# A change to a kernel

A Trainium2 kernel in raw Bass for eight cores. Each change is traced through the code before it is run; then its result is given, and at the end why.

## The inputs

From the reference program:

~~~python
kernel_name = 'mk_sandwich_d2_jaxref_1024_3e81e3'
~~~

The reference program's inputs, by name, type and shape, before any split over the cores:

~~~text
L0_attn_x: float32 [8, 4096, 1024]
L0_attn_gamma: float32 [1024]
L0_attn_w_qkv: float32 [3072, 1024]
L0_attn_w_out: float32 [1024, 1024]
L0_ffn_rhs: float32 [1024, 1024]
L1_attn_gamma: float32 [1024]
L1_attn_w_qkv: float32 [3072, 1024]
L1_attn_w_out: float32 [1024, 1024]
L1_ffn_qweights: int32 [6, 1024, 1024]
L1_ffn_scales: float32 [6, 1024, 64]
L1_ffn_biases: float32 [6, 1024]
L1_ffn_lora_a: float32 [6, 32, 1024]
L1_ffn_lora_b: float32 [6, 1024, 32]
L1_ffn_ln_gamma: float32 [3, 1024]
L1_ffn_ln_beta: float32 [3, 1024]
~~~

## The kernel

This version passes the check below. Parts that the changes do not touch are left out, as marked.

~~~python
from collections import namedtuple
import numpy as np
import ml_dtypes
import concourse.bass as bass
import concourse.mybir as mybir
from concourse.bass_utils import run_bass_kernel_spmd
F32 = mybir.dt.float32
BF16 = mybir.dt.bfloat16
I32 = mybir.dt.int32
AF = mybir.ActivationFunctionType
ALU = mybir.AluOpType
AX = mybir.AxisListType
# ... lines 13 to 17 left out
H = 8
NF = D // 128
SCALE = float(128) ** -0.5
MAGIC = 12582912.0
EPS = 1e-5
LAG = 4
RF = 8
NSLOT = 72 * H
def q_first(qt):
    return qt * (qt + 1)
SCORE, VALUE = [], []
for _h in range(H):
    for _qt in range(NQ):
        _full = [(_h, _qt, "F", k) for k in range(2 * _qt)]
        _diag = [(_h, _qt, "D", k) for k in range(2)]
        SCORE += _diag + _full
        VALUE += _full + _diag
QEND = {72 * h + q_first(qt + 1) - 1: 8 * h + qt for h in range(H) for qt in range(NQ)}
BATCHES = [qt // 2 + 1 for qt in range(NQ)]
def batch_of(h, qt, j):
    return 20 * h + sum(BATCHES[:qt]) + j // 4
def f_index(h, qt, k):
    return 56 * h + qt * (qt - 1) + k
# ... lines 41 to 50 stand in the diff
def side_groups(l, h):
# ... lines 52 to 60 stand in the diff
    if l == 1 and h < 7:
        more = [("W", 14 * h + k) for k in range(14) if 14 * h + k < 96]
# ... lines 63 to 69 stand in the diff
    return merged + more[len(early):]
# ... lines 71 to 104 stand in the diff
GROUP, BEGIN, END = {}, {}, {}
# ... lines 106 to 112 stand in the diff
            END[_l, _s // 72, _k, _a] = _s
GROUPS = [SIDE0[0] + PLAN[0][1], SIDE0[1] + PLAN[1][1]]
RING_AT = {}
RING_S, RING_L = {}, {}
for _n, (_s, _k, _a) in enumerate(RING):
    RING_AT.setdefault(_s, []).append((_n, _k, _a))
    (RING_S if _k == "S" else RING_L)[_a] = _n
def head_groups(l, h):
    return max([SIDE0[l]] + [GROUP[k] + 1 for k in GROUP if k[0] == l and k[1] <= h])
HEAD_GROUPS = {(l, h): head_groups(l, h) for l in range(2) for h in range(H)}
def units_of(l, h):
    gh = 8 * l + h
    out = []
    if l == 1 and h == 0:
        out += [("A", 0), ("B", 0)]
    if gh + 2 < 16:
        out += [("q", gh + 2), ("k", gh + 2)]
        if gh % 2 == 0 and gh < 12:
            out += [("v", 2 * (gh // 2 + 2)), ("v", 2 * (gh // 2 + 2) + 1)]
    if l == 1 and 0 <= h < 5:
        out += [("A", h + 1), ("B", h + 1)]
    return out
def unit_slots(l, h):
# ... lines 136 to 138 left out
    return [1 + 10 * n if k not in "AB" else {"A": 49, "B": 59}[k] for n, (k, _) in enumerate(us)]
FRONT = [("q", 0), ("k", 0), ("v", 0), ("v", 1), ("q", 1), ("k", 1), ("v", 2), ("v", 3)]
UNIT0, _n = {}, len(FRONT)
for _l in range(2):
    for _h in range(H):
        UNIT0[_l, _h] = _n
        _n += len(units_of(_l, _h))
# ... lines 146 to 151 left out
class Mem:
    def __init__(self, nc):
# ... lines 154 to 159 left out
        self.ones32 = C("ones32", [128, 32], BF16)
# ... lines 161 to 176 left out
        self.rsc = C("rsc", [128, 8], F32)
        self.ra = C("ra", [128, 4], F32)
        self.wsum = C("wsum", [128, 4], F32)
        for n in ("ss1 sd1 r1 sx1 ss2 nm2 tm2 v2 sd2 am r2 a2 ra2 iv il e3 sz ssz nm3 tm3 v3 sd3 r3 "
                  "sx2 ss4 nm4 tm4 cm cf").split():
            self.put_stat(n)
        self.v4 = C("v4", [128, 2, 8], F32)
        self.s4 = C("s4", [128, 2, 8], F32)
        self.shift = C("shift", [128, 32], F32)
        self.region("X", 4096)
        self.region("XN", 65536)
        self.region("V", 32768)
        self.region("KQ", 32768)
        self.region("WQ", 16384)
        self.region("WK", 73728)
        assert self.off <= nc.sbuf_top, (self.off, nc.sbuf_top)
        P = self.put
        self.junk = P("junk", [128, 1024], BF16, "X", 0)
        self.xnT = P("xnT", [128, 8, 4096], BF16, "XN", 0)
        self.v = [P(f"v{i}", [128, 32, 256], BF16, "V", 16384 * i) for i in range(2)]
        self.kT = [P(f"kT{i}", [128, 4096], BF16, "KQ", 16384 * i) for i in range(2)]
        self.qT = [P(f"qT{i}", [128, 4096], BF16, "KQ", 16384 * i + 8192) for i in range(2)]
        self.wqk = [P(f"wqk{i}", [128, 2, 8, 128], BF16, "WQ", 4096 * i) for i in range(2)]
# ... lines 200 to 206 stand in the diff
        self.lr = [P(f"lr{i}", [128, 512], F32, "WK", 40448 + 2048 * i) for i in range(2)]
        self.hi = [P(f"hi{i}", [128, 512], BF16, "WK", 44544 + 1024 * i) for i in range(2)]
        self.ot = [P(f"ot{i}", [128, 512], BF16, "WK", 46592 + 1024 * i) for i in range(2)]
        FO = 49152
        self.wout = P("wout", [128, 8, 1024], BF16, "WK", FO)
        self.rst = P("rst", [128, 1024], F32, "WK", FO + 16384)
        self.rqb = P("rqb", [128, 1024], BF16, "WK", FO + 20480)
        self.rev = P("rev", [128, 8, 128], BF16, "WK", FO + 22528)
        self.qw = [P(f"qw{i}", [128, 1024], I32, "WK", FO + 4096 * i) for i in range(2)]
        self.sc = [P(f"sc{i}", [128, 1024], F32, "WK", FO + 8192 + 4096 * i) for i in range(2)]
        self.wf = P("wf", [128, 1024], F32, "WK", FO + 16384)
        self.wb = [P(f"wb{i}", [128, 1024], BF16, "WK", FO + 20480 + 2048 * i) for i in range(2)]
        self.xp = [P(f"xp{i}", [128, 1024], F32, *(("V", 16384 + 4096 * i) if i < 4 else ("KQ", 4096 * i)))
                   for i in range(8)]
        self.bst = [P(f"bst{i}", [128, 1024], F32, "WK", FO + 4096 * i) for i in range(3)]
        self.x1 = [P(f"x1_{i}", [128, 1024], F32, *(("V", 16384 + 4096 * i) if i < 4 else ("WK", 4096 * (i - 4))))
                   for i in range(8)]
        self.qrhs = P("qrhs", [128, 8, 1024], BF16, "KQ", 16384)
        self.z = [P(f"z{i}", [128, 1024], F32, "WK", 16384 + 4096 * i) for i in range(2)]
        self.c = [P(f"c{i}", [128, 1024], F32, "WK", 24576 + 4096 * i) for i in range(2)]
        self.ao = [P(f"ao{i}", [128, 8, 256], BF16, "WK", 32768 + 4096 * i) for i in range(2)]
        self.rsb = P("rsb", [128, 1024], F32, "WK", 40960)
        self.qb = [P(f"qb{i}", [128, 1024], BF16, "WK", 45056 + 2048 * i) for i in range(2)]
        self.qTt = [P(f"qTt{i}", [128, 8, 128], BF16, "WK", FO + 16384 + 2048 * i) for i in range(2)]
        self.xn = [P(f"xn{i}", [128, 1024], BF16, "WK", FO + 20480 + 2048 * i) for i in range(2)]
        self.x3 = [P(f"x3_{i}", [128, 1024], F32, "WK", 16384 + 4096 * i if i < 4 else FO + 4096 * i)
# ... lines 233 to 235 left out
        at = [("KQ", 0), ("KQ", 8192), ("KQ", 16384), ("KQ", 24576), ("WQ", 0), ("WQ", 8192), ("WK", 0), ("WK", 8192)]
        self.hT = [P(f"hT{i}", [128, 8, 512], BF16, *at[i]) for i in range(8)]
        self.yS = [P(f"yS{i}", [128, 8, 512], BF16, "WK", 16384 + 8192 * i) for i in range(2)]
        self.sqb = [P(f"sqb{i}", [128, 512], BF16, "WK", 32768 + 1024 * i) for i in range(4)]
        self.rs = [P(f"rs{i}", [128, 512], F32, "WK", 36864 + 2048 * i) for i in range(2)]
        self.lnt = P("lnt", [128, 512], F32, "WK", 40960)
        self.bbc = P("bbc", [128, 1024], F32, "WK", 43008)
        self.zf = [P(f"zf{i}", [128, 1024], F32, "WK", FO + 4096 * i) for i in range(4)]
        self.xf = [P(f"xf{i}", [128, 1024], F32, "WK", FO + 16384 + 4096 * i) for i in range(2)]
        self.ps = nc.alloc_psum_tensor("ps", [128, 8, 512], F32)
# ... lines 246 to 248 left out
        self.off += (nbytes + 31) & ~31
        return t
    def put_stat(self, name):
        self.base[name] = self.new("st_" + name, [128, 8], F32)
    def st(self, name, a, n=1):
        return self.base[name][:, a % 8:a % 8 + n]
    def region(self, name, nbytes):
        self.size[name] = (self.off, nbytes)
        self.off += nbytes
    def put(self, name, shape, dtype, region, sub):
        nbytes = int(np.prod(shape[1:])) * (2 if dtype == BF16 else 4)
        off, size = self.size[region]
        assert sub + nbytes <= size, (name, sub, nbytes, size)
        return self.nc.alloc_sbuf_tensor_at(name, shape, dtype, offset=off + sub)
    def bank(self, b):
        return self.ps[:, b, :]
    def pair(self, b):
        return self.ps[:, b:b + 2, :].rearrange("p a b -> p (a b)")
    def turned(self, b):
        return self.ps[:, b, :].bitcast(BF16)
    def res(self, st, t):
        if st == 2:
            return self.x3[t % 5][:]
# ... lines 272 to 278 stand in the diff
    "zm zs zr x1 f2 g1 g2 cn iv pt pq tp te ym zk l2 m1 m2 "
    "x2 o2 q1 q2 q3 xn up ue qm qe "
    "Wd0 Wd1 Wd2 Wd3 Wd4 Wd5 bbd yy ae de ysq yst yln yrs yu yg fm2 fz fsq fv fln fr ft fi fx xf0 xf1 out0 out1"
).split()
Sems = namedtuple("Sems", SEMS)
def semaphores(nc):
    return Sems(**{n: nc.alloc_semaphore(n) for n in SEMS})
def need(e, sem, v):
    if v > 0:
        e.wait_ge(sem, v)
def at(inst, sem, v):
    if v > 0:
        inst._wait_ge(sem, v)
    return inst
class Chain:
    def __init__(self, sem, n=0):
        self.sem, self.n = sem, n
    def __call__(self, inst):
        at(inst, self.sem, self.n).then_inc(self.sem)
        self.n += 1
        return inst
    def last(self, inst, sem):
        return at(inst, self.sem, self.n).then_inc(sem)
class Squares:
    def __init__(self, junk):
        self.junk, self.prev = junk, None
    def __call__(self, e, src, out, sem, n):
        inst = e.activation(self.junk[:], src, AF.Square, accum_out=out)
# ... lines 307 to 323 left out
def attention_done(e, S, l):
    e.wait_ge(S.sm, NRING * (l + 1))
    e.wait_ge(S.ex, NRING * (l + 1))
    e.wait_ge(S.rn, 64 * (l + 1))
    e.wait_ge(S.mk, 128 * (l + 1))
    e.wait_ge(S.fe, GROUPS[l])
    e.wait_ge(S.on, 64 * (l + 1))
    e.wait_ge(S.woc, 8 * (l + 1))
    e.wait_ge(S.od0, 512 * (l + 1))
    e.wait_ge(S.od1, 512 * (l + 1))
# ... lines 334 to 339 left out
def projection_done(e, S):
    e.wait_ge(S.up, 96)
    for n, s in enumerate((S.xo0, S.xo1, S.xo2, S.xo3, S.xo4)):
# ... lines 343 to 345 left out
def load_unit(e, M, S, io, n, unit):
    kind, a = unit
    need(e, S.wk, n)
    if kind in "AB":
# ... lines 350 to 375 left out
def sync_attn(e, M, S, io, l):
    od, fq, fs, fo = (S.od0, S.od1), (S.fq0, S.fq1), (S.fs0, S.fs1), (S.fo0, S.fo1)
    heads = io[f"ao{l}"]
    for i in range(NSLOT + 4):
        h, s = min(i // 72, H - 1), i - 72 * min(i // 72, H - 1)
        for n, at_slot in enumerate(unit_slots(l, h)):
            if s == at_slot:
                load_unit(e, M, S, io, UNIT0[l, h] + n, units_of(l, h)[n])
        if l == 0 and h == 6:
            for r in range(8):
                if s == max(0, BEGIN[0, 6, "R", r] - 432 - 14):
                    need(e, S.rr, r)
                    e.dma_start(out=M.rst[:], in_=io["rhsT"][tile_rows(r), :]).then_inc(S.rl, 16)
                if s == END[0, 6, "R", r] - 432 + 1:
                    e.wait_ge(S.fe, GROUP[0, 6, "R", r] + 1)
# ... lines 391 to 396 left out
        if l == 1 and h < 7:
            for b in range(48):
                u = (1, (2 * b) // 14, "W", 2 * b)
                if i == BEGIN[u] - 10:
                    need(e, S.fp, b - 1)
# ... lines 402 to 409 left out
        if h == 7 and s % 8 == 0 and s < 64:
# ... lines 411 to 414 left out
            need(e, S.woc, 8 * l + s // 8)
            e.wait_ge(S.rr, 8)
            e.dma_start(out=M.rst[:], in_=io[f"woutT{l}"][tile_rows(s // 8), :]).then_inc(S.wol, 16)
        if l == 1 and h == 7 and s in (12, 20, 28, 36):
            n = (s - 12) // 8
            e.wait_ge(S.fm, HEAD_GROUPS[1, 6])
            e.dma_start(out=M.W[n][:], in_=io["wfold"][n].rearrange("(a p) o -> p a o", p=128)).then_inc(
                (S.Wd0, S.Wd1, S.Wd2, S.Wd3)[n], 16)
        if i - 3 in QEND:
            hq = QEND[i - 3]
            e.wait_ge(S.on, 64 * l + hq + 1)
            e.dma_start(out=heads[hq // 8, :, 512 * (hq % 8):512 * (hq % 8) + 512], in_=M.ot[hq % 2][:]).then_inc(od[hq % 2], 16)
def load_heads(e, M, S, io, l, R):
    n = 16 * l + R
    need(e, S.zm, 2 * (n - 1))
# ... lines 430 to 486 left out
def sync_last(e, M, S, io):
    xf, out = (S.xf0, S.xf1), (S.out0, S.out1)
    projection_done(e, S)
    def load(n):
        need(e, out[n % 2], 16 * (n // 2))
# ... lines 492 to 514 left out
def mm(e, out, lhs, rhs, start, stop):
    return e.matmul(out, lhs, rhs, start=start, stop=stop, skip_group_check=True)
def pe_turn(e, M, S, n, src):
    need(e, S.ue, n - 1)
    e.wait_ge(S.xn, n + 1)
    for j in range(NF):
        inst = e.transpose(M.turned(4 + n % 2)[:, 128 * j:128 * j + 128], src[:, 128 * j:128 * j + 128], M.ident[:])
    inst.then_inc(S.up)
def pe_first_head(e, M, S, st, C, x):
    n = 32 * st + 4 * C + x
    bank = M.bank(6 + n % 2)
# ... lines 526 to 528 left out
    need(e, S.qe, n - 1)
    if x < 2:
        for j in range(NF):
            inst = mm(e, bank, M.wqk[0][:, 1 - x, j, :], M.xnT[:, j, 512 * C:512 * C + 512], j == 0, j == NF - 1)
    else:
        for i in range(2):
            t = 4 * C + 2 * (x - 2) + i
            for j in range(NF):
                inst = mm(e, bank[:, 256 * i:256 * i + 256], M.xnT[:, j, tile_rows(t)], M.wv[0][:, j, :], j == 0, j == NF - 1)
    inst.then_inc(S.qm)
def pe_first(e, M, S):
    for R in range(18):
        if R < 16:
            for n in (2 * R, 2 * R + 1):
                pe_turn(e, M, S, n, M.xn[n % 2])
        if R >= 2 and R % 2 == 0:
            pe_first_head(e, M, S, 0, (R - 2) // 2, 0)
            pe_first_head(e, M, S, 0, (R - 2) // 2, 1)
        elif R >= 3:
            pe_first_head(e, M, S, 0, (R - 3) // 2, 2)
            pe_first_head(e, M, S, 0, (R - 3) // 2, 3)
def pe_bound(e, M, S, gh, g, kind, a, m):
    if m == 0:
# ... lines 552 to 558 stand in the diff
        e.wait_ge(S.gx, gh + 1)
        e.transpose(M.ps[0:2, 7, 0:128], M.kq2[:], M.idf[:]).then_inc(S.fm)
    else:
        e.wait_ge(S.gy, gh + 1)
        for c in range(4):
            inst = mm(e, M.ps[32 * c:32 * c + 32, 7, 0:2], M.ones2[:], M.dg[:], True, True)
        inst.then_inc(S.fm)
def pe_side(e, M, S, l, h, g, kind, a, m):
    gh, b = 8 * l + h + 1, (h + 1) % 2
    bank = M.bank(7)
    if kind in "NG":
        pe_bound(e, M, S, gh, g, kind, a, m)
        return
    if m == 0:
        need(e, S.fe, g)
        if kind in "KQ" and a == 0:
            e.wait_ge(S.wk, unit_end(gh - 2))
    if kind in "KQ":
        inst = mm(e, bank, M.wqk[gh % 2][:, 1 if kind == "K" else 0, m, :], M.xnT[:, m, 512 * a:512 * a + 512], m == 0, m == 7)
    elif kind == "V":
        t = 2 * a + m // 8
        inst = mm(e, bank[:, 256 * (m // 8):256 * (m // 8) + 256], M.xnT[:, m % 8, tile_rows(t)],
                  M.wv[(h // 2 + 1) % 2][:, m % 8, :], m % 8 == 0, m % 8 == 7)
    elif kind == "R":
        if m == 0:
            e.wait_ge(S.rr, a + 1)
        inst = e.transpose(M.turned(7)[:, 128 * m:128 * m + 128], M.rqb[:, 128 * m:128 * m + 128], M.ident[:])
    else:
        i, j, half = a // 16, a % 16 // 2, a % 2
        if a % 16 == 0:
            e.wait_ge(S.wk, LOW_DONE[i])
        inst = mm(e, bank, M.la[i % 2][:, tile_rows(j)], M.lb[i % 2][:, 512 * half:512 * half + 512], True, True)
    if m == SIZE[kind] - 1:
        inst.then_inc(S.fm)
def pe_ring(e, M, S, l, pos, kind, arg):
    n = NRING * l + pos
    b = 2 * (n % 2)
    need(e, S.ex, n - 1)
    if kind == "L":
        e.wait_ge(S.tt, 64 * l + arg + 1)
        mm(e, M.bank(b), M.mean128[:], M.hi[arg % 2][:], True, True).then_inc(S.sm)
        return
    h, qt, form, k = SCORE[arg]
    if arg % 72 == 0 and h > 0:
        e.wait_ge(S.fe, GROUP[l, h - 1, "Q", 7] + 1)
    kT, qT = M.kT[h % 2], M.qT[h % 2]
    q0 = 512 * qt
    if form == "F":
        for i in range(2):
            inst = mm(e, M.bank(b + i), kT[:, tile_rows(2 * k + i)], qT[:, q0:q0 + 512], True, True)
    elif k == 0:
        mm(e, M.bank(b), kT[:, tile_rows(4 * qt)], qT[:, q0:q0 + 512], True, True)
        inst = mm(e, M.bank(b + 1)[:, 0:384], kT[:, tile_rows(4 * qt + 1)], qT[:, q0 + 128:q0 + 512], True, True)
    else:
        mm(e, M.bank(b)[:, 0:256], kT[:, tile_rows(4 * qt + 2)], qT[:, q0 + 256:q0 + 512], True, True)
        inst = mm(e, M.bank(b)[:, 256:384], kT[:, tile_rows(4 * qt + 3)], qT[:, q0 + 384:q0 + 512], True, True)
    inst.then_inc(S.sm)
def parts(M, step):
    h, qt, form, k = step
    if form == "F":
        p = M.pf[f_index(h, qt, k) % RF]
        return [(2 * k + i, p[:, 512 * i:512 * i + 512], 0) for i in range(2)]
    p = M.pd[(8 * h + qt) % 3] if h >= 0 else None
    if k == 0:
        return [(4 * qt, p[:, 0:512], 0), (4 * qt + 1, p[:, 512:896], 128)]
    return [(4 * qt + 2, p[:, 896:1152], 256), (4 * qt + 3, p[:, 1152:1280], 384)]
def pe_values(e, M, S, l, i):
    h, qt, form, k = VALUE[i]
    hq = 64 * l + 8 * h + qt
    first = i == 72 * h + q_first(qt)
    last = i == 72 * h + q_first(qt + 1) - 1
    if i % 144 == 0 and h > 0:
        e.wait_ge(S.fe, GROUP[l, h - 1, "V", 15] + 1)
    if form == "F":
# ... lines 633 to 640 stand in the diff
                  first and c == 0, last and c == 1)
    if last:
        inst.then_inc(S.sv)
def pe_sums(e, M, S, l, i):
    h, qt, form, k = VALUE[i]
    j = i - 72 * h - q_first(qt)
    steps = range(i - j % 4, i + 1)
    if j < 4:
        need(e, S.tt, 64 * l + 8 * h + qt)
        if qt == 0:
            for c in range(4):
                mm(e, M.ps[32 * c:32 * c + 32, 6, :], M.zeros32[:], M.kT[h % 2][:, 0:512], True, False)
    for n, s in enumerate(steps):
        for c, (kc, p, off) in enumerate(parts(M, VALUE[s])):
            x = 2 * n + c
            inst = mm(e, M.ps[32 * (x % 4):32 * (x % 4) + 32, 6, off:512], M.ones32[:], p,
                      j < 4 and x < 4 and qt > 0, i in QEND and x >= 2 * len(steps) - 4)
    inst.then_inc(S.su)
def pe_attn(e, M, S, l):
    for n, (kind, a) in enumerate((("N", 0), ("N", 1), ("N", 2), ("N", 3), ("G", 1), ("G", 2))):
        for m in range(SIZE[kind]):
# ... lines 662 to 675 stand in the diff
def pe_project(e, M, S, l, t):
    n = 32 * l + t
    b = 0 if l == 0 else 2 * (t % 2)
    behind = 1 if l == 0 else 2
    if t >= behind:
        e.wait_ge(S.x1, n - behind + 1)
        e.wait_ge(S.zs, n - behind + 1)
    e.wait_ge((S.ap0, S.ap1)[t // 2 % 2], 16 * (8 * l + t // 4 + 1))
    ao = M.ao[t // 2 % 2]
    for half in range(2):
        for j in range(NF):
            inst = mm(e, M.bank(b + half), ao[:, j, 128 * (t % 2):128 * (t % 2) + 128],
                      M.wout[:, j, 512 * half:512 * half + 512], j == 0, j == NF - 1)
    inst.then_inc(S.zm)
def pe_between(e, M, S):
    def first_head(R, part):
        if R >= 5 and R % 2 == 1:
            pe_first_head(e, M, S, 1, (R - 5) // 2, part)
        elif R >= 6:
            pe_first_head(e, M, S, 1, (R - 6) // 2, 2 + part)
    def quantised(t):
        need(e, S.te, t - 1)
        need(e, S.ue, 32 + t - 3 if t >= 4 else 0)
# ... lines 699 to 702 left out
    def f0(t):
        e.wait_ge(S.te, t + 1)
        need(e, S.zk, t)
        if t == 0:
            e.wait_ge(S.qld, 32)
        for half in range(2):
            for j in range(NF):
                inst = mm(e, M.bank(2 + half), M.qTt[t % 2][:, j, :], M.qrhs[:, j, 512 * half:512 * half + 512], j == 0, j == NF - 1)
        inst.then_inc(S.ym)
    for R in range(21):
# ... lines 713 to 722 left out
        if 3 <= R < 19:
            for t in (2 * R - 6, 2 * R - 5):
                need(e, S.te, min(t + 3, 32))
# ... lines 726 to 749 left out
Y_OWNER = []
# ... lines 751 to 755 left out
def pe_last(e, M, S):
    def stats(m, oc):
        e.wait_ge(S.ysq, 8 * m + oc + 1)
        if oc == 0:
            need(e, S.yln, m)
        mm(e, M.bank(7), M.mean128[:], M.sqb[oc % 4][:], oc == 0, oc == 7).then_inc(S.yst)
    W = (S.Wd0, S.Wd1, S.Wd2, S.Wd3, S.Wd4, S.Wd5)
# ... lines 763 to 765 left out
    for n in range(48):
        g, s, k = last_item(n)
        behind = last_item(n - 1)[2] % 2 == 0 if n else False
        before = first_ordinal(n - 1) if behind else 0
# ... lines 770 to 774 left out
        for oc in range(8):
            if k < 5:
                y = y_groups(n) + oc
                if y >= 3:
                    first, count = Y_OWNER[y - 3]
                    e.wait_ge(S.ae if first else S.de, count)
                src = M.hT[g] if k % 2 == 0 else M.yS[s]
                for j in range(NF):
                    inst = mm(e, M.bank(4 + y % 3), M.W[k][:, j, tile_rows(oc)], src[:, j, :], j == 0, j == NF - 1)
                inst.then_inc(S.yy)
            else:
                tile, half = 4 * g + oc // 2, oc % 2
                if half == 0:
                    need(e, S.fz, tile - 1)
                out = M.bank(2 * (tile % 2) + half)
                for j in range(NF):
                    mm(e, out, M.yS[s][:, j, tile_rows(oc // 2)], M.W[k][:, j, 512 * half:512 * half + 512], j == 0, False)
                for j in range(4):
                    inst = mm(e, out[:, tile_rows(j)], M.hT[g][:, 4 * half + j, tile_rows(oc // 2)], M.ident[:], False, j == 3)
# ... lines 794 to 813 left out
def act_first_head(e, M, S, st, C, x):
    n = 32 * st + 4 * C + x
    e.wait_ge(S.qm, n + 1)
    bank = M.bank(6 + n % 2)
    if x < 2:
        dst = (M.kT[0], M.qT[0])[x][:, 512 * C:512 * C + 512]
        e.activation(dst, bank, AF.Copy).then_inc(S.qe)
    else:
        dst = M.v[0][:, 4 * C + 2 * x - 4:4 * C + 2 * x - 2, :].rearrange("p a b -> p (a b)")
        e.activation(dst, bank, AF.Copy).then_inc(S.qe)
# ... lines 824 to 846 left out
def act_attn(e, M, S, l):
    e.preload_act_table_set("natural_log_exp_and_others")
    for pos, (_, kind, arg) in enumerate(RING):
        n = NRING * l + pos
        b = 2 * (n % 2)
        if kind == "L":
            hq = 64 * l + arg
            need(e, S.on, hq - 1)
            e.activation(M.lr[hq % 2][:], M.bank(b), AF.Ln, scale=64.0)._wait_ge(S.sm, n + 1).then_inc(S.ex)
            e.activation(M.lr[hq % 2][:], M.lr[hq % 2][:], AF.Exp, scale=-1.0)._wait_ge(S.ex, n + 1).then_inc(S.rn)
            continue
        h, qt, form, k = SCORE[arg]
        bias = M.negM[:, 8 * l + h:8 * l + h + 1]
        if arg % 72 == 0:
            e.wait_ge(S.ng, 8 * l + h + 1)
        if form == "F":
            f = f_index(h, qt, k)
            if f >= RF:
                e.wait_ge(S.su, 160 * l + F_BATCH[f - RF] + 1)
            e.activation(M.pf[f % RF][:], M.pair(b), AF.Exp, bias=bias, scale=SCALE)._wait_ge(S.sm, n + 1).then_inc(S.ex)
            continue
        hq = 8 * h + qt
        if hq >= 3:
            e.wait_ge(S.su, 160 * l + Q_BATCH[hq - 3] + 1)
        src, dst = (M.pair(b)[:, 0:896], M.pd[hq % 3][:, 0:896]) if k == 0 else (M.bank(b)[:, 0:384], M.pd[hq % 3][:, 896:1280])
        e.activation(dst, src, AF.Exp, bias=bias, scale=SCALE)._wait_ge(S.sm, n + 1).then_inc(S.ex)
# ... lines 873 to 878 left out
def act_between(e, M, S, squares):
# ... lines 880 to 891 left out
    for R in range(21):
# ... lines 893 to 895 left out
        if 2 <= R < 18:
            for t in (a - 4, a - 3):
                e.wait_ge(S.tp, t + 1)
                need(e, S.ym, t - 1)
# ... lines 900 to 917 left out
        if R < 16:
            for t in (a, a + 1):
                need(e, S.pq, t - 1)
# ... lines 921 to 938 left out
def act_last(e, M, S, squares):
    def root(m):
        e.wait_ge(S.yst, 8 * m + 8)
        need(e, S.yrs, m)
        e.preload_act_table_set("natural_log_exp_and_others")
        e.activation(M.lnt[:], M.bank(7), AF.Ln, bias=M.eps[:]).then_inc(S.yln)
        need(e, S.yu, 8 * m - 8)
# ... lines 946 to 966 left out
    for n in range(49):
# ... lines 968 to 970 left out
        for oc in range(8):
            if k in (0, 2, 4):
                y = y_groups(n) + oc
                e.wait_ge(S.yy, y + 1)
                e.activation(M.yS[s][:, oc, :], M.bank(4 + y % 3), AF.Identity, bias=M.bcol[:, k, oc:oc + 1]).then_inc(S.ae)
# ... lines 976 to 989 left out
def dve_program(e, M, S):
    for t, x in ((M.ones32, 1.0), (M.zeros32, 0.0), (M.mean128, 1.0 / D), (M.ones2, 1.0), (M.eps, EPS)):
# ... lines 992 to 995 left out
    own = Chain(S.dv)
# ... lines 997 to 1006 left out
def dve_unit(e, M, S, own, n, unit):
    kind, a = unit
    e.wait_ge(S.wl, 16 * (n + 1))
    if kind in "AB":
        src = M.stage[0:32, :, :].rearrange("p a b -> p (a b)")
        dst = (M.la if kind == "A" else M.lb)[a % 2]
        if a >= 2:
            e.wait_ge(S.fm, GROUP[1, (16 * a - 17) // 14, "W", 16 * a - 17] + 1)
        e.tensor_copy(dst[0:32, :], src).then_inc(S.wk)
# ... lines 1016 to 1023 left out
def dve_turned(e, M, S, st, n):
    e.wait_ge(S.up, n + 1)
    t = n % 32
    src = M.turned(4 + n % 2).rearrange("p (a b) -> p a b", a=8)
# ... lines 1028 to 1031 left out
    e.tensor_copy(dst, src).then_inc(S.ue)
# ... lines 1033 to 1050 left out
def dve_first(e, M, S, own):
    xd = (S.xd0, S.xd1, S.xd2, S.xd3, S.xd4, S.xd5, S.xd6, S.xd7)
    def sums(R):
        for t in (2 * R, 2 * R + 1):
            e.wait_ge(xd[t % 8], 16 * (t // 8 + 1))
            e.reduce_sum(M.st("sx2", t), M.xp[t % 8][:], axis=AX.X).then_inc(S.x2)
    sums(0)
    for R in range(17):
        if R < 16:
            dve_spread(e, M, S, own, 0, R, (S.x2, 2 * R + 2))
        if R >= 1:
            dve_turned(e, M, S, 0, 2 * R - 2)
            dve_turned(e, M, S, 0, 2 * R - 1)
        if R + 1 < 16:
            sums(R + 1)
        if R < 16:
            dve_coefficients(e, M, S, own, 0, R)
        if R < 8:
            dve_unit(e, M, S, own, R, FRONT[R])
        if R in (8, 9, 10):
            n = R - 8
            e.wait_ge((S.bd0, S.bd1, S.bd2)[n], 16)
            own(e.reduce_sum(M.bsum[:, n:n + 1], M.bst[n][:], axis=AX.X))
            own(e.tensor_scalar(M.bsum[:, n:n + 1], M.bsum[:, n:n + 1], -1.0 / D, None, ALU.mult))
# ... lines 1075 to 1087 stand in the diff
        e.reduce_max(M.kq4[:, a:a + 1], M.bank(7), axis=AX.X).then_inc(S.fe)
        if a == 3:
            e.wait_ge(S.fe, g + 1)
            e.tensor_tensor(M.kq2[:], M.kq4[:, 0:4:2], M.kq4[:, 1:4:2], ALU.max).then_inc(S.gx)
    elif a == 1:
        e.reduce_max(M.m2[:], M.ps[0:2, 7, 0:128], axis=AX.X).then_inc(S.fe)
        e.wait_ge(S.fe, g + 1)
        e.tensor_scalar(M.dg[:], M.idf[0:2, 0:2], M.m2[:], None, ALU.mult).then_inc(S.gy)
    else:
        e.reduce_sum(M.gm[:], M.ps[:, 7, 0:2], axis=AX.X).then_inc(S.fe)
        e.wait_ge(S.fe, g + 1)
        e.tensor_scalar(M.negM[:, gh:gh + 1], M.gm[:], -0.5 * SCALE, None, ALU.mult).then_inc(S.ng)
def dve_side(e, M, S, own, l, h, kind, a):
    g = GROUP[l, h, kind, a]
    gh, b = 8 * l + h + 1, (h + 1) % 2
    if kind in "NG":
        dve_bound(e, M, S, own, l, gh, kind, a, g)
        return
    e.wait_ge(S.fm, g + 1)
    if kind in "KQ":
        dst = (M.kT if kind == "K" else M.qT)[b][:, 512 * a:512 * a + 512]
        e.tensor_copy(dst, M.bank(7)).then_inc(S.fe)
    elif kind == "V":
        dst = M.v[(h // 2 + 1) % 2][:, 2 * a:2 * a + 2, :].rearrange("p a b -> p (a b)")
        e.tensor_copy(dst, M.bank(7)).then_inc(S.fe)
    elif kind == "R":
        need(e, S.rw, 16 * a)
# ... lines 1115 to 1117 left out
def dve_product(e, M, S, own, b):
    e.wait_ge((S.fq0, S.fq1)[b % 2], 16 * (b // 2 + 1))
    e.wait_ge((S.fs0, S.fs1)[b % 2], 128 * (b // 2 + 1))
    need(e, S.fw, b)
    at(e.scalar_tensor_tensor(M.wf[:], M.qw[b % 2][:], -7.5, M.sc[b % 2][:], ALU.add, ALU.mult), S.dv, own.n).then_inc(S.fp)
def dve_fold(e, M, S, own, u, g):
    b, half = u // 2, u % 2
    lo, hi = 512 * half, 512 * half + 512
    wf, wb = M.wf[:, lo:hi], M.wb[b % 2]
    if half == 0:
        e.wait_ge(S.fp, b + 1)
        need(e, (S.fo0, S.fo1)[b % 2], 16 * (b // 2))
    if (b // 8) % 2 == 1:
        e.scalar_tensor_tensor(wb[:, lo:hi], wf, 1.0 / 7.5, M.bank(7), ALU.mult, ALU.add).then_inc(S.fe)
        if half == 1:
            e.wait_ge(S.fe, g + 1)
            own.last(e.memset(M.wsum[:, 3:4], 0.0), S.fw)
    else:
        e.scalar_tensor_tensor(wf, wf, 1.0 / 7.5, M.bank(7), ALU.mult, ALU.add,
                               accum_out=M.wsum[:, half:half + 1]).then_inc(S.fe)
        if half == 1:
            e.wait_ge(S.fe, g + 1)
            own(e.tensor_tensor(M.wsum[:, 2:3], M.wsum[:, 0:1], M.wsum[:, 1:2], ALU.add))
            own(e.tensor_scalar(M.wsum[:, 2:3], M.wsum[:, 2:3], -1.0 / D, None, ALU.mult))
            own.last(e.tensor_scalar(wb[:], M.wf[:], M.wsum[:, 2:3], None, ALU.add), S.fw)
def dve_attn(e, M, S, own, l):
    if l == 1:
# ... lines 1145 to 1152 stand in the diff
            hq = 64 * l + QEND[i - 3]
# ... lines 1154 to 1162 stand in the diff
            hq = 64 * l + QEND[i]
            e.wait_ge(S.su, 160 * l + Q_BATCH[QEND[i]] + 1)
            if hq >= 2:
                e.wait_ge(S.sm, NRING * ((hq - 2) // 64) + RING_L[(hq - 2) % 64] + 1)
# ... lines 1167 to 1172 stand in the diff
                    e.wait_ge(S.fm, HEAD_GROUPS[l, h - 1])
                dve_unit(e, M, S, own, UNIT0[l, h] + n, units_of(l, h)[n])
        if l == 0 and h == 6:
            for r in range(8):
                if i == max(BEGIN[0, 6, "R", r] - 7, END.get((0, 6, "R", r - 1), 432)):
                    dve_quantise(e, M, S, own, r)
        for b in range(48 if l == 1 and h < 7 else 0):
            if i == max(BEGIN[1, b // 7, "W", 2 * b] - 3, END.get((1, b // 7, "W", 2 * b - 1), 0)):
                dve_product(e, M, S, own, b)
        if h == 7 and s % 8 == 4 and s < 64:
            dve_output_weights(e, M, S, own, l, s // 8)
def dve_quantise(e, M, S, own, r):
    e.wait_ge(S.rl, 16 * (r + 1))
    own(e.tensor_reduce(M.ra[:, 0:1], M.rst[:], AX.X, ALU.max, apply_absolute_value=True))
    own(e.tensor_scalar(M.rsc[:, r:r + 1], M.ra[:, 0:1], 1e-12, 1.0 / 127.0, ALU.max, ALU.mult))
    own(e.reciprocal(M.ra[:, 1:2], M.rsc[:, r:r + 1]))
    own(e.tensor_scalar(M.rst[:], M.rst[:], M.ra[:, 1:2], MAGIC, ALU.mult, ALU.add))
    if r:
        e.wait_ge(S.fm, GROUP[0, 6, "R", r - 1] + 1)
    own.last(e.tensor_scalar(M.rqb[:], M.rst[:], -MAGIC, None, ALU.add), S.rr)
def dve_output_weights(e, M, S, own, l, j):
    e.wait_ge(S.wol, 16 * (8 * l + j + 1))
    own(e.reduce_sum(M.ra[:, 2:3], M.rst[:], axis=AX.X))
    own(e.tensor_scalar(M.ra[:, 3:4], M.ra[:, 2:3], -1.0 / D, None, ALU.mult))
    own.last(e.tensor_scalar(M.wout[:, j, :], M.rst[:], M.ra[:, 3:4], None, ALU.add), S.woc)
def dve_project(e, M, S, own, l, t):
    n = 32 * l + t
    xd = (S.xd0, S.xd1, S.xd2, S.xd3, S.xd4, S.xd5, S.xd6, S.xd7)
    x, base, total = (M.x1[t % 8], 16 * (4 + t // 8 + 1), "sx1") if l == 0 else (M.x3[t % 5], 16 * (8 + t // 5 + 1), "sx2")
# ... lines 1202 to 1205 left out
    own.last(e.scalar_tensor_tensor(x[:], z, M.st("r1", t), x[:], ALU.mult, ALU.add, accum_out=M.st(total, t)), S.x1)
def dve_between(e, M, S, own):
    def product(t):
        e.wait_ge(S.ym, t + 1)
        at(e.scalar_tensor_tensor(M.z[t % 2][:], M.pair(2), 1.0, M.rsb[:], ALU.mult, ALU.mult,
                                  accum_out=M.st("sz", t)), S.dv, own.n).then_inc(S.zk)
    for R in range(21):
# ... lines 1213 to 1236 left out
        if 2 <= R < 18:
# ... lines 1238 to 1248 left out
            for t in (b, b + 1):
                x = M.x1[t % 8]
                at(e.scalar_tensor_tensor(x[:], M.z[t % 2][:], M.st("r3", t), x[:], ALU.mult, ALU.add,
# ... lines 1252 to 1278 left out
def dve_last(e, M, S, own):
# ... lines 1280 to 1301 left out
    for n in range(49):
# ... lines 1303 to 1305 left out
        for oc in range(8):
            if k in (0, 2, 4):
                q = 8 * first_ordinal(n) + oc
                e.wait_ge(S.ae, q + 1)
                need(e, S.yst, q - 3)
                y = M.yS[s][:, oc, :]
                e.tensor_tensor(M.sqb[oc % 4][:], y, y, ALU.mult).then_inc(S.ysq)
            elif k in (1, 3):
# ... lines 1314 to 1316 left out
                e.scalar_tensor_tensor(h, M.bank(4 + y % 3), M.bcol[:, k, oc:oc + 1], h, ALU.add, ALU.add).then_inc(S.de)
            elif k == 5 and oc % 2 == 1:
                t = oc // 2
                e.wait_ge(S.fm2, 4 * g + t + 1)
                need(e, S.fx, 4 * (g - 1) + t + 1)
                at(e.scalar_tensor_tensor(M.zf[t][:], M.pair(2 * (t % 2)), 1.0, M.bbc[:], ALU.mult, ALU.add,
# ... lines 1323 to 1338 left out
    pool_last(e, M, S)
def pool_normal(e, M, S, st, R):
    e.wait_ge(S.q3, 16 * st + R + 1)
    for t in (2 * R, 2 * R + 1):
        n = 32 * st + t
        need(e, S.up, n - 1)
        e.tensor_scalar(M.xn[t % 2][:], M.res(st, t), M.st("nm4", t), M.st("cf", t), ALU.add, ALU.mult).then_inc(S.xn)
def pool_first(e, M, S):
    for R in range(16):
        pool_normal(e, M, S, 0, R)
def pool_attn(e, M, S, l):
    for i in range(-LAG, NSLOT):
        for pos, kind, arg in RING_AT.get(i, ()):
            if kind == "S" and SCORE[arg][2] == "D":
                h, qt, _, k = SCORE[arg]
                e.wait_ge(S.ex, NRING * l + pos + 1)
                p = M.pd[(8 * h + qt) % 3]
                if k == 0:
                    d = p[:, 0:1024].rearrange("p (a b) -> p a b", a=2)[:, :, 0:128]
                else:
                    d = p[:, 768:1280].rearrange("p (a b) -> p a b", a=2)[:, :, 128:256]
                e.affine_select(d, d, [[0, 2], [1, 128]], ALU.is_ge, 0.0, base=0, channel_multiplier=-1).then_inc(S.mk)
# ... lines 1361 to 1376 stand in the diff
            pool_normal(e, M, S, 1, R - 3)
        if R < 16:
            e.wait_ge(S.iv, R + 1)
            for t in (2 * R, 2 * R + 1):
                c = M.c[t % 2][:]
                e.tensor_scalar(c, c, M.st("iv", t), MAGIC, ALU.mult, ALU.add).then_inc(S.pt)
            for t in (2 * R, 2 * R + 1):
                need(e, S.tp, t - 1)
                e.wait_ge(S.pt, t + 1)
                e.tensor_scalar(M.qb[t % 2][:], M.c[t % 2][:], -MAGIC, 1.0, ALU.add, ALU.mult).then_inc(S.pq)
def pool_projection(e, M, S):
    for R in range(16):
        pool_normal(e, M, S, 2, R)
def pool_last(e, M, S):
    for n in range(32):
        e.wait_ge(S.fi, n + 1)
        e.wait_ge((S.xf0, S.xf1)[n % 2], 16 * (n // 2 + 1))
        x = M.xf[n % 2][:]
        e.tensor_tensor(x, M.zf[n % 4][:], x, ALU.add).then_inc(S.fx)
def build_program():
    nc = bass.Bass("TRN2", target_bir_lowering=False, dynamic_dma_scratch_size=512)
    M = Mem(nc)
    S = semaphores(nc)
    io = {}
    for name, shape, dtype, kind in (
        ("x", [SEQ, D], F32, "ExternalInput"), ("out", [SEQ, D], F32, "ExternalOutput"),
        ("xr", [SEQ, D], F32, "Internal"), ("ao0", [H, 128, SEQ], BF16, "Internal"), ("ao1", [H, 128, SEQ], BF16, "Internal"),
        ("wfold", [6, D, D], BF16, "Internal"), ("qr", [D, D], BF16, "Internal"), ("rsd", [D], F32, "Internal"),
        ("wqkvT0", [D, 3 * D], F32, "ExternalInput"), ("woutT0", [D, D], F32, "ExternalInput"),
        ("wqkvT1", [D, 3 * D], F32, "ExternalInput"), ("woutT1", [D, D], F32, "ExternalInput"),
# ... lines 1407 to 1451 left out
~~~

## The check

Each version is built for the chip and then run in the instruction-level simulator with its race detector on. The run must end, and the outputs must be finite and agree with the reference within bounds. A version can fail by a data race, a semaphore race, a deadlock, NaN or inf, wrong values, a read of memory that it has not written, or a refusal by the build. The simulator fills memory that was never written with NaN and refuses most reads of bytes that still belong to an earlier tile. The race detector takes semaphore waits and drains, with what follows from them, as order. Queue order serves between TensorE's matmuls and transposes, except in the row-tile case below; on another engine it does not order a compute instruction's write after an earlier compute instruction's read, whatever the distance. It also counts as data races, when nothing orders them, two engines on one PSUM bank and 32-partition quadrant, reads included; two matmuls from different row tiles of one tiling mode into one bank and quadrant; and two Pool instructions in which different Q7 cores both read or both write the same 16 partitions, the cores being counted from each operand's start partition. A wait on an engine's compute instruction covers its earlier compute instructions. Most reads of SBUF or PSUM bytes last written under another tensor's name are refused, padding included.

## Change 1, to the kernel above

~~~diff
--- before.py
+++ after.py
@@ -41,10 +41,10 @@
 def ring_order():
     out = []
     for i in range(-LAG, NSLOT + 3):
+        if 0 <= i + LAG < NSLOT:
+            out.append((i, "S", i + LAG))
         if i - 2 in QEND:
             out.append((i, "L", QEND[i - 2]))
-        if 0 <= i + LAG < NSLOT:
-            out.append((i, "S", i + LAG))
     return out
 RING = ring_order()
 NRING = len(RING)
@@ -52,9 +52,10 @@
     out = []
     vs = [("V", 8 * (h % 2) + g) for g in range(8)] if h < 6 else []
     if h < 7:
-        out += [("K", c) for c in range(8)]
-        out += [("N", 0)] + [("Q", c) for c in range(4)] + [("N", 1)] + [("Q", c) for c in range(4, 8)]
-        out += vs[:2] + [("N", 2), ("N", 3)] + vs[2:5] + [("G", 1)] + vs[5:6] + [("G", 2)] + vs[6:]
+        out += [("K", c) for c in range(5)] + [("N", 0)] + [("K", c) for c in range(5, 8)]
+        out += [("Q", 0), ("N", 1)] + [("Q", c) for c in range(1, 5)]
+        out += [("N", 2)] + [("Q", c) for c in range(5, 8)]
+        out += vs[:2] + [("N", 3)] + vs[2:5] + [("G", 1)] + vs[5:6] + [("G", 2)] + vs[6:]
     more = []
     if l == 0 and h == 6:
         more = [("R", i) for i in range(8)]
@@ -63,7 +64,8 @@
     if not more:
         return out
     late = 3 if h == 6 and l == 1 else 0
-    merged, rest, early = out[:6], out[6:], more[:len(more) - late]
+    front = 8 if l == 1 and h == 0 else 6
+    merged, rest, early = out[:front], out[front:], more[:len(more) - late]
     for n, g in enumerate(early):
         merged.append(g)
         merged += rest[n * len(rest) // len(early):(n + 1) * len(rest) // len(early)]
@@ -71,34 +73,26 @@
 SIZE = {"K": 8, "Q": 8, "V": 16, "N": 4, "G": 1, "R": 8, "W": 1}
 COST = {"K": 1.0, "Q": 1.0, "V": 0.5, "N": 0.4, "G": 0.5, "R": 0.4, "W": 1.0}
 def side_plan(l):
-    plan = [[] for _ in range(NSLOT)]
+    plan = [[] for _ in range(2 * NSLOT)]
     index = 0
     for h in range(H):
         groups = side_groups(l, h)
         todo = [(index + n, k, a, m) for n, (k, a) in enumerate(groups) for m in range(SIZE[k])]
         index += len(groups)
         total = sum(COST[k] for _, k, _, _ in todo)
-        slots = 62 if h == 6 else 68
-        done, at = 0.0, 0
-        for s in range(slots):
-            fresh = True
-            while at < len(todo) and (done < total * (s + 1) / slots):
-                g, k, a, m = todo[at]
-                if m == 0 and not fresh:
+        halves = 2 * (64 if h == 6 else 68)
+        done, n, free = 0.0, 0, 0
+        for p in range(2 * 72):
+            while n < len(todo) and done < total * (p + 1) / halves:
+                g, k, a, m = todo[n]
+                if m == 0 and p < free:
                     break
-                plan[72 * h + s].append(todo[at])
+                plan[144 * h + p].append(todo[n])
                 done += COST[k]
-                at += 1
+                n += 1
                 if m == SIZE[k] - 1:
-                    fresh = False
-        s = slots
-        while at < len(todo):
-            g, k, a, m = todo[at]
-            if m == 0 and at and plan[72 * h + s]:
-                s += 1
-            assert s < 72, (l, h, s, at, len(todo))
-            plan[72 * h + s].append(todo[at])
-            at += 1
+                    free = p + 2
+        assert n == len(todo), (l, h, n, len(todo))
     return plan, index
 PLAN = [side_plan(l) for l in range(2)]
 SIDE0 = [6, 12 + PLAN[0][1]]
@@ -106,7 +100,7 @@
 for _l in range(2):
     for _n, _k in enumerate((("N", 0), ("N", 1), ("N", 2), ("N", 3), ("G", 1), ("G", 2))):
         GROUP[_l, -1, _k[0], _k[1]] = SIDE0[_l] - 6 + _n
-    for _s, _todo in enumerate(PLAN[_l][0]):
+    for _s, _todo in enumerate([_x + _y for _x, _y in zip(PLAN[_l][0][0::2], PLAN[_l][0][1::2])]):
         for _g, _k, _a, _m in _todo:
             GROUP[_l, _s // 72, _k, _a] = SIDE0[_l] + _g
             BEGIN.setdefault((_l, _s // 72, _k, _a), _s)
@@ -200,7 +194,8 @@
         self.wv = [P(f"wv{i}", [128, 8, 256], BF16, "WQ", 8192 + 4096 * i) for i in range(2)]
         self.pf = [P(f"pf{i}", [128, 1024], BF16, "WK", 2048 * i) for i in range(RF)]
         self.pd = [P(f"pd{i}", [128, 1280], BF16, "WK", 16384 + 2560 * i) for i in range(3)]
-        self.sq = [P(f"sq{i}", [128, 512], BF16, "WK", 24064 + 1024 * i) for i in range(8)]
+        self.sq = [P(f"sq{i}", [128, 512], BF16, "WK", 24064 + 1024 * i) for i in range(6)]
+        self.oc = P("oc", [128, 512], F32, "WK", 30208)
         self.stage = P("stage", [128, 8, 128], F32, "WK", 32256)
         self.la = [P("la0", [128, 1024], BF16, "WK", 36352), P("la1", [128, 1024], BF16, "X", 0)]
         self.lb = [P("lb0", [128, 1024], BF16, "WK", 38400), P("lb1", [128, 1024], BF16, "X", 2048)]
@@ -272,7 +267,7 @@
         return (self.xp if st == 0 else self.x1)[t % 8][:]
 SEMS = (
     "cdma cset dv bd0 bd1 bd2 wl wk "
-    "sm ex su hc tt rg rn sv on mk od0 od1 "
+    "sm ex su hc tt rg rn sv on oc mk od0 od1 "
     "fm fe sqd gx gy ng "
     "rl rd rr rq rw wol woc fq0 fq1 fs0 fs1 fp fw fo0 fo1 "
     "xd0 xd1 xd2 xd3 xd4 xd5 xd6 xd7 xo0 xo1 xo2 xo3 xo4 xo5 xo6 xo7 ap0 ap1 qld rsl "
@@ -552,7 +547,7 @@
         need(e, S.fe, g)
     if kind == "N":
         e.wait_ge(S.sqd, 16 * gh + 4 * a + m + 1)
-        inst = mm(e, M.ps[32 * m:32 * m + 32, 7, :], M.ones32[:], M.sq[(4 * a + m) % 8][:], True, True)
+        inst = mm(e, M.ps[32 * m:32 * m + 32, 7, :], M.ones32[:], M.sq[(4 * a + m) % 6][:], True, True)
         if m == 3:
             inst.then_inc(S.fm)
     elif a == 1:
@@ -633,8 +628,11 @@
         e.wait_ge(S.ex, NRING * l + RING_S[72 * h + q_first(qt) + 2 + k] + 1)
     else:
         e.wait_ge(S.mk, 2 * hq + k + 1)
-    if first:
-        need(e, S.on, hq - 1)
+    if first and hq >= 2:
+        if hq % 8 == 1:
+            e.wait_ge(S.oc, hq // 8)
+        else:
+            e.wait_ge(S.on, hq - 1)
     v = M.v[(h // 2) % 2]
     for c, (kc, p, off) in enumerate(parts(M, VALUE[i])):
         inst = mm(e, M.bank(4 + hq % 2)[:, off:512], v[:, kc, 128 * (h % 2):128 * (h % 2) + 128], p,
@@ -662,14 +660,18 @@
             pe_bound(e, M, S, 8 * l, SIDE0[l] - 6 + n, kind, a, m)
     for i in range(-LAG, NSLOT + 3):
         for pos, kind, arg in RING_AT.get(i, ()):
-            pe_ring(e, M, S, l, pos, kind, arg)
+            if kind == "S":
+                pe_ring(e, M, S, l, pos, kind, arg)
+        if 0 <= i < NSLOT:
+            for g, kind, a, m in PLAN[l][0][2 * i]:
+                pe_side(e, M, S, l, i // 72, SIDE0[l] + g, kind, a, m)
+            pe_values(e, M, S, l, i)
+        for pos, kind, arg in RING_AT.get(i, ()):
+            if kind == "L":
+                pe_ring(e, M, S, l, pos, kind, arg)
         if not 0 <= i < NSLOT:
             continue
-        todo = PLAN[l][0][i]
-        for g, kind, a, m in todo[:(len(todo) + 1) // 2]:
-            pe_side(e, M, S, l, i // 72, SIDE0[l] + g, kind, a, m)
-        pe_values(e, M, S, l, i)
-        for g, kind, a, m in todo[(len(todo) + 1) // 2:]:
+        for g, kind, a, m in PLAN[l][0][2 * i + 1]:
             pe_side(e, M, S, l, i // 72, SIDE0[l] + g, kind, a, m)
         if i in QEND or (i - 72 * (i // 72) - q_first(VALUE[i][1])) % 4 == 3:
             pe_sums(e, M, S, l, i)
@@ -1075,13 +1077,12 @@
             own(e.tensor_scalar(M.bcol[:, 2 * n, :], M.bcol[:, 2 * n, :], M.bsum[:, n:n + 1], None, ALU.add))
 def dve_first_squares(e, M, S, l):
     for c in range(16):
-        n = SIDE0[l] - 6 + (0 if c < 12 else 1)
-        if c >= 8 and c % 4 == 0:
-            e.wait_ge(S.fm, n + 1)
+        if c >= 6:
+            e.wait_ge(S.fm, SIDE0[l] - 6 + (c - 6) // 4 + 1)
         src = (M.kT[0] if c < 8 else M.qT[0])[:, 512 * (c % 8):512 * (c % 8) + 512]
-        e.tensor_tensor(M.sq[c % 8][:], src, src, ALU.mult).then_inc(S.sqd)
-        if c >= 11 and c % 4 == 3:
-            dve_bound(e, M, S, None, l, l * 8, "N", {11: 0, 15: 1}[c], SIDE0[l] - 6 + {11: 0, 15: 1}[c])
+        e.tensor_tensor(M.sq[c % 6][:], src, src, ALU.mult).then_inc(S.sqd)
+        if c % 4 == 1 and c >= 5:
+            dve_bound(e, M, S, None, l, l * 8, "N", c // 4 - 1, SIDE0[l] - 6 + c // 4 - 1)
 def dve_bound(e, M, S, own, l, gh, kind, a, g):
     e.wait_ge(S.fm, g + 1)
     if kind == "N":
@@ -1145,8 +1146,8 @@
         for t in (M.la[0], M.la[1], M.lb[0], M.lb[1]):
             own(e.memset(t[:], 0.0))
     dve_first_squares(e, M, S, l)
-    for n, (kind, a) in enumerate((("N", 2), ("N", 3), ("G", 1), ("G", 2))):
-        dve_bound(e, M, S, own, l, 8 * l, kind, a, SIDE0[l] - 4 + n)
+    for n, (kind, a) in enumerate((("N", 3), ("G", 1), ("G", 2))):
+        dve_bound(e, M, S, own, l, 8 * l, kind, a, SIDE0[l] - 3 + n)
     for i in range(NSLOT + 4):
         h, s = min(i // 72, H - 1), i - 72 * min(i // 72, H - 1)
         if i - 3 in QEND:
@@ -1154,9 +1155,11 @@
             e.wait_ge(S.sv, hq + 1)
             e.wait_ge(S.rn, hq + 1)
             need(e, (S.od0, S.od1)[hq % 2], 16 * (hq // 2))
-            e.tensor_tensor(M.ot[hq % 2][:], M.bank(4 + hq % 2), M.lr[hq % 2][:], ALU.mult).then_inc(S.on)
+            if hq % 8 == 7:
+                e.wait_ge(S.oc, hq // 8 + 1)
+            e.tensor_tensor(M.ot[hq % 2][:], M.oc[:] if hq % 8 == 7 else M.bank(4 + hq % 2), M.lr[hq % 2][:], ALU.mult).then_inc(S.on)
         if i < NSLOT:
-            for g, kind, a, m in PLAN[l][0][i]:
+            for g, kind, a, m in PLAN[l][0][2 * i] + PLAN[l][0][2 * i + 1]:
                 if m == SIZE[kind] - 1:
                     dve_side(e, M, S, own, l, i // 72, kind, a)
         if i in QEND:
@@ -1167,6 +1170,10 @@
             e.tensor_copy(M.hi[hq % 2][:], M.bank(6)).then_inc(S.hc)
             e.scalar_tensor_tensor(M.hi[hq % 2][:], M.hi[hq % 2][:], M.lowrow[:], M.bank(6), ALU.mult,
                                    ALU.add)._wait_ge(S.hc, hq + 1).then_inc(S.tt)
+            if hq % 8 == 7:
+                e.wait_ge(S.sv, hq + 1)
+                need(e, S.on, hq - 7)
+                e.tensor_copy(M.oc[:], M.bank(4 + hq % 2)).then_inc(S.oc)
         for n, at_slot in enumerate(unit_slots(l, h)):
             if s == at_slot + 5:
                 if n == 0 and h > 0:
@@ -1361,16 +1368,16 @@
         if i < 0:
             continue
         h = i // 72
-        for g, kind, a, m in PLAN[l][0][i]:
+        for g, kind, a, m in PLAN[l][0][2 * i] + PLAN[l][0][2 * i + 1]:
             if kind in "KQ" and m == 7:
                 c = a + (8 if kind == "Q" else 0)
                 e.wait_ge(S.fe, SIDE0[l] + g + 1)
-                if c < 8:
-                    e.wait_ge(S.fm, GROUP[l, h - 1, "N", 2 + c // 4] + 1)
+                if c < 6:
+                    e.wait_ge(S.fm, GROUP[l, h - 1, "N", (c + 10) // 4] + 1)
                 else:
-                    e.wait_ge(S.fm, GROUP[l, h, "N", c // 4 - 2] + 1)
+                    e.wait_ge(S.fm, GROUP[l, h, "N", (c - 6) // 4] + 1)
                 src = (M.kT if kind == "K" else M.qT)[(h + 1) % 2][:, 512 * a:512 * a + 512]
-                e.tensor_tensor(M.sq[c % 8][:], src, src, ALU.mult).then_inc(S.sqd)
+                e.tensor_tensor(M.sq[c % 6][:], src, src, ALU.mult).then_inc(S.sqd)
 def pool_between(e, M, S):
     for R in range(19):
         if R >= 3:
~~~

### Trace

1. Diff in order.
 - `ring_order`: in a slot the score entry "S" now precedes the sum entry "L"; ring parity and score banks 0-3 follow.
 - `side_groups`: K/N/Q order changes; `front` is 8 for l=1, h=0.
 - `side_plan`: plan in half slots (1152 lists), with a start gap `free = p + 2`.
 - GROUP/BEGIN/END are built from joined halves.
 - `sq` goes from 8 to 6 buffers; new `oc` [128,512] F32 at WK 30208; new semaphore `oc`.
 - `pe_bound`, `dve_first_squares`, `pool_attn`: modulo 6 and new fm waits.
 - `pe_values`: a different wait before a bank 4/5 restart.
 - `pe_attn`: S, half, values, L, half, sums.
 - `dve_attn`: copies bank 5 to `oc` for qt 7 and outputs from it.

2. Space. `sq` takes 24064 + 6*1024 = 30208, and `oc` takes 2048 bytes up to 32256, where `stage` starts. These are the old sq6 and sq7 bytes, so there is no growth or overlap. `oc` is written only by `e.tensor_copy(M.oc[:], M.bank(4 + hq % 2))` and read only by the output `tensor_tensor` behind `e.wait_ge(S.oc, hq // 8 + 1)`. PSUM fp32 to SBUF fp32 is legal on VectorE, and the output then has two SBUF inputs, also legal.

3. Do six `sq` buffers lose a reader? Chunk c replaces chunk c-6, whose reader is N group (c-6)//4. c=6..9 wait for N0, 10..13 for N1, 14 and 15 for N2, which matches. Across heads, slots 0..3 hold old chunks 12..15 (N3) and slots 4, 5 hold 10, 11 (N2). The wait is `(c + 10) // 4`: c=0 and c=1 give 2, yet slots 0 and 1 were read by N3. That is too weak taken alone. The line above it is `e.wait_ge(S.fe, SIDE0[l] + g + 1)` for this head's K group, and S.fe counts groups in order. The old N3 is an earlier group, and its `reduce_max` came after a wait on its fm. So N3's matmuls are ordered before the write. The suspicion closes on the fe line.

4. First squares: c=5 fires `dve_bound` a=0, c=9 a=1, c=13 a=2. N0 needs squares 0..3, N1 4..7, N2 8..11, all issued before the bound. c=6 waits SIDE0-6+0+1, which is N0. PE's `need(e, S.fe, g)` for N1 is met by bound 0 at c=5. The tail handles N3, G1, G2 from SIDE0-3, and SIDE0-6+3 agrees.

5. Can N and the squares block each other? Order: K0-4, N0, K5-7, Q0, N1, Q1-4, N2, Q5-7, V V, N3. N0 needs chunk 3 (K3), N1 chunk 7 (K7), N2 chunk 11 (Q3), N3 chunk 15 (Q7); each source precedes. GpSimd's waits: chunk 6 needs N0 (issued), 10 needs N1, 14 needs N2, again all earlier. Tightest is h=6, where V is empty and N3 follows Q7. For l=1 the total is 147.4 over 128 halves. Q7's last item lands at p=121 (slot 60), and N3 at p=123 (slot 61). VectorE and GpSimd handle slot 60 without needing slot 61.

6. Are slot deadlines met? Head h+1's first score is at slot 68 and waits for Q7's fe; ACT also waits for `ng`. PE's score at slot 70 needs that exponential, so G2 must be issued by slot 69. For h=6, l=1: N3 123, W 125, G1 127, G2 129 (slot 64), last W at 135. For l=0 (total 161): Q7 122, N3 124, R7 126, G1 128, G2 130 (slot 65). Other heads put V groups after G2. All groups end before half 144, so the assertion holds.

7. Bank 7 handoff: a group ending at p lets the next start at p+2, always a later slot. VectorE evacuates in the slot of p, so `need(e, S.fe, g)` cannot wait on a later VectorE slot. `dve_product` fires at max(BEGIN-3, END of the previous W); it comes after the sides of that slot and before the next W slot, which is fine.

8. W0 in l=1, h=0 needs units A0 and B0. The body of `unit_slots` is partly left out; its printed return suggests starts 1 and 11, so VectorE work at 6 and 16. With front 8, the done cost before W0 is 56+1.6=57.6 of 213.4 over 136 halves. K6 ends at p=36, so W0 is at p=38, slot 19, after 16. Later A/B refills (a=2..5 at VectorE slots 54 and 64) wait for W 15, 31, 47, 63, at positions 2, 4, 6, 8 of heads 1..4, by about slot 42.

9. R in h=6, l=0: R starts are about 5 to 8 slots apart. The load of r at BEGIN-14 waits for `rr` r, from VectorE at most about 3 slots ahead. VectorE's unit work follows its load by 5 slots, so no circle forms.

10. Ring order: PE issues S then L per slot, ACT and RING alike. After slot i with an L, S(i+1) has index n+2 and needs S(i)'s exponential. That may wait for a sum batch: at i=21 the score is qt 4, k=3, f=15, reusing f=7 of qt 3, whose batch ends at slot 15. At qt 6, f=33 reuses 25, batch end slot 37, against i=43. At i=57, f=45 reuses 37, around slot 49. None is later. L at QEND+2 needs `tt` from VectorE slot QEND, and the output at QEND+3 needs `rn` from it. Order is kept.

11. Banks 4 and 5: hq=9 starts bank 5 after `oc` ≥ 1, the copy of hq=7. hq=8 waits on ≥ 7, so hq=6 has been read; hq=10 waits on ≥ 9. hq=65 waits oc ≥ 8, all of layer 0. The copy waits sv ≥ hq+1, and PE issued those values before the slot's sums. Overwriting `oc` at hq=15 has `need(e, S.on, 8)`, which covers hq=7's read. At layer end, `on` ≥ 64 covers the last read before the bytes change name.

12. Weighing: the riskiest access is GpSimd writing sq0 and sq1 for a new head with a wait naming N2; the fe wait closes it. Slot deadlines hold by several halves. The remaining doubt is the unprinted `unit_slots` body and helper lines. The forecast is a pass.

Verdict before the run: it passes the check (chance of passing: 82 in 100).

### Result

The version passed the check. It also gave the right result on a Trainium2 chip.

## Why change 1 passed

A near version deadlocked:

~~~text
DeadlockException: Deadlock detected!
simulate(): machine quiescent with 6 timeline(s) still parked — deadlock:
  Core 0: PE waits for DVE, DVE waits for PE.
  Core 0: PE is stuck at I-23369 (EventSemaphore, just before kernel.py:510): wk (Sem107) is 33 and must be >= 34. DVE I-4348 (TensorCopy, kernel.py:1016) would add 1, but comes 4 instructions after I-4344, where DVE is stuck; 26 more instructions would add to it.
  Core 0: DVE is stuck at I-4344 (EventSemaphore, just before kernel.py:1136): fm (Sem121) is 228 and must be >= 229. PE I-23370 (Matmult, kernel.py:510) would add 1, but comes 1 instruction after I-23369, where PE is stuck; 291 more instructions would add to it.
[cut]
~~~

From that version to this one:

~~~diff
--- before.py
+++ after.py
@@ -65,5 +65,6 @@
         return out
     late = 3 if h == 6 and l == 1 else 0
-    merged, rest, early = out[:6], out[6:], more[:len(more) - late]
+    front = 8 if l == 1 and h == 0 else 6
+    merged, rest, early = out[:front], out[front:], more[:len(more) - late]
     for n, g in enumerate(early):
         merged.append(g)
~~~

Layer 1, head 0 was the weak place. PE's W0 runs `e.wait_ge(S.wk, LOW_DONE[i])`. By `units_of`, A0 is unit 32 and B0 unit 33, so it needs wk 34, counted by B0's copy on VectorE. In `dve_attn` a slot's sides come before its units, so W0 must lie in a slot after that copy.

The new order makes `out[:6]` K0-4 and N0, costing 41.6 instead of 48. N0 ends at half 26 and W0 starts at half 28, slot 14. W0 is then group 222 + 6 = 228. The near run shows this: VectorE stuck at fm 228 for 229, PE at wk 33 for 34, and the missing copy 4 instructions behind VectorE's wait.

`front = 8 if l == 1 and h == 0 else 6` puts K5 and K6 first. W0 becomes group 230, at half 38, slot 19.

The copy's slot is not printed, but it follows: the earlier kernel passed with W0 in slot 15 and the near one hung in slot 14, so it is 14. The ordering rule comes from the code; the cycle comes from the message.

Elsewhere, the fe wait protects `sq`, and `need(e, S.on, hq - 7)` protects `oc`.

The trace in hindsight. Step 8 decided it: it found W0's dependence on B0 and placed W0 in slot 19, which recounts correctly. Its copy slot is false: "its printed return suggests starts 1 and 11, so VectorE work at 6 and 16". The printed return gives A 49 and B 59, and 1 + 10n only to other kinds, so left-out lines must set A0 and B0. A copy in slot 16 would also have hung the earlier kernel, whose W0 was in slot 15; the runs give slot 14. The margin is therefore five slots, not three. That part rested on a guess, and the pass settles the `unit_slots` doubt for this schedule. Step 3's fe argument and the half-slot counts of steps 5 and 6 recount correctly.

To carry over. When a change reorders or respaces side groups in a static schedule, recompute the slot of each group whose PE work waits on a VectorE unit copy, and check that VectorE issues that copy before it waits for that group.
